# DLRM tower: embedding gathers, two pairwise interaction layers, top MLP

A Trainium2 kernel in raw Bass, and a series of changes to it. Each change is traced through the code, then its result is given.

The kernel handles 8 batch tiles of 128 rows as 64 groups, each group covering four embedding dimensions. Pool gathers a tile's 32 field rows into one half of `emb`; TensorE transposes a group into `xt_ps`, ScalarE copies it to `xt`, and the sync engine spreads it through the DRAM scratch `x_rows` into `x_here`, `z` and `z_far`. VectorE forms the pair products, which are split into high and low parts and multiplied by `w0` into `c_ps`; the result times `w1` fills PSUM banks that ScalarE and Pool, or VectorE alone, scale by `xs` and add up. Each engine runs its own stream with a software pipeline one to two groups deep, and counted semaphores order every hand-over. After the loop the pooled sums and the dense features go through a three-layer MLP to `y_sb`.

## The inputs

The reference program's inputs, by name, type and shape:

~~~text
dense_ctx: float32 [1024, 16]
ids: int32 [1024, 32]
tbl_0: float32 [12500, 32]
tbl_1: float32 [1000, 32]
tbl_2: float32 [1250, 32]
tbl_3: float32 [125000, 32]
tbl_4: float32 [1250, 32]
tbl_5: float32 [125000, 32]
tbl_6: float32 [1000, 32]
tbl_7: float32 [12500, 32]
tbl_8: float32 [125000, 32]
tbl_9: float32 [1250, 32]
tbl_10: float32 [12500, 32]
tbl_11: float32 [1250, 32]
tbl_12: float32 [1000, 32]
tbl_13: float32 [1250, 32]
tbl_14: float32 [1000, 32]
tbl_15: float32 [125000, 32]
tbl_16: float32 [1250, 32]
tbl_17: float32 [1250, 32]
tbl_18: float32 [1250, 32]
tbl_19: float32 [12500, 32]
tbl_20: float32 [1000, 32]
tbl_21: float32 [1000, 32]
tbl_22: float32 [1250, 32]
tbl_23: float32 [1000, 32]
tbl_24: float32 [1250, 32]
tbl_25: float32 [1000, 32]
tbl_26: float32 [125000, 32]
tbl_27: float32 [1250, 32]
tbl_28: float32 [125000, 32]
tbl_29: float32 [12500, 32]
tbl_30: float32 [1250, 32]
tbl_31: float32 [12500, 32]
W_top1: float32 [272, 512]
b_top1: float32 [512]
W_top2: float32 [512, 256]
b_top2: float32 [256]
W_top3: float32 [256, 1]
L0_rec_filter_0: float32 [1, 1024, 128]
L0_rec_filter_1: float32 [1, 4096, 128]
~~~

## The kernel

This version passes the check below.

~~~python
import concourse.bass as bass
from concourse import mybir
from contextlib import ExitStack
F32 = mybir.dt.float32
F32R = mybir.dt.float32r
U32 = mybir.dt.uint32
ALU = mybir.AluOpType
ACT = mybir.ActivationFunctionType
AX = mybir.AxisListType
P = 128
BATCH, FIELDS, DIM = 1024, 32, 32
TILES = BATCH // P
N1, N2 = 128, 128
DENSE = 16
HID1, HID2 = 512, 256
HALF = BATCH // 2
STEPS = 4
GROUPS = TILES * DIM // STEPS
GROUPS_PER_TILE = DIM // STEPS
COLS = STEPS * P
OFFSETS = FIELDS // 2 + 1
PAIRS = FIELDS * (FIELDS // 2) + FIELDS // 2
FULL = FIELDS * (FIELDS // 2) // P
CHUNKS = FULL + 1
ORDER = [0, 1, 2, 4, 3]
ZCOLS = FULL * P
LOADS = 6
BANKS = FIELDS * N2 // 512
HPB = 512 // N2
SLOTS = STEPS * BANKS
PATTERN = ['SVSSVSVS', 'VSVSVSVS', 'SVSSVSVS', 'VSVSVSVS']
OWNER = "".join(PATTERN)
S_BANKS, V_BANKS = OWNER.count("S"), OWNER.count("V")
S_MOST = max(p.count("S") for p in PATTERN)
RING_S, RING_V = 2, 4
V_AHEAD = RING_V * HPB
TREE = [p.count("S") - 2 for p in PATTERN]
GATHERS_BY = [5, 5, 5, 6, 6, 5, 0, 0]
def count(per_group, g, event):
    pair, odd = g
    return pair * (2 * per_group) + (odd * per_group + event + 1)
def flat(g):
    return g[0] * 2 + g[1]
def is_first(g):
    return isinstance(g[0], int) and flat(g) == 0
def tile_of(group, most=TILES - 1):
    tile = group >> 3
    return tile if isinstance(tile, int) else tile.with_bounds(min_val=0, max_val=most)
def later(g, n):
    return (g[0], g[1] + n)
def own(s):
    return OWNER[:s].count(OWNER[s]), OWNER[s - s % BANKS:s].count(OWNER[s])
def dlrm_tower(nc, ids, dense, tables, w_top1, b_top1, w_top2, b_top2, w_top3, w0_a, w0_b, w1,
               x_rows, out):
    ctx = ExitStack()
    with ctx:
        def sb(name, shape, dt=F32):
            return ctx.enter_context(nc.sbuf_tensor(name, shape, dt))
        def pb(name):
            return ctx.enter_context(nc.psum_tensor(name, [P, 512], F32))
        def sem(name):
            return ctx.enter_context(nc.semaphore(name))
        ids_sb = sb("ids_sb", [P, TILES, FIELDS], mybir.dt.int32)
        index = sb("index", [P, 2, FIELDS], mybir.dt.int32)
        emb = sb("emb", [P, 2, FIELDS, DIM])
        emb_d = emb[:, :, :, :].rearrange("p t f d -> p t d f")
        xe = sb("xe", [P, STEPS, FIELDS])
        xt = sb("xt", [P, P])
        x_here = sb("x_here", [P, COLS])
        xs = sb("xs", [P, 2, STEPS, FIELDS])
        z = sb("z", [P, FULL, COLS])
        z_far = sb("z_far", [P, P])
        z_hi = sb("z_hi", [P, 2, COLS], F32R)
        z_lo = sb("z_lo", [P, 2, COLS], F32R)
        w0_sb = sb("w0_sb", [P, 2, FULL + STEPS, N1])
        w0_sum = sb("w0_sum", [P, FULL + STEPS, N1])
        w0_hi = sb("w0_hi", [P, FULL + STEPS, N1], F32R)
        w0_lo = sb("w0_lo", [P, FULL + STEPS, N1], F32R)
        w1_hi = sb("w1_hi", [P, FIELDS * N2], F32R)
        w1_lo = sb("w1_lo", [P, FIELDS * N2], F32R)
        p_hi = sb("p_hi", [P, 2, COLS], F32R)
        p_lo = sb("p_lo", [P, 2, COLS], F32R)
        scaled = sb("scaled", [P, 2, S_MOST * 512])
        part_s = sb("part_s", [P, 2, STEPS, 2, N2])
        part_v = sb("part_v", [P, 2, STEPS, 2, N2])
        parts = sb("parts", [P, STEPS, 2, N2])
        cur2 = sb("cur2", [P, STEPS, N2])
        sum1 = sb("sum1", [P, TILES, COLS])
        sum2 = sb("sum2", [P, TILES + 1, STEPS * N2])
        ident = sb("ident", [P, P])
        wt1 = sb("wt1", [P, 3, HID1])
        wt2 = sb("wt2", [P, HID1 // P, HID2])
        wt3 = sb("wt3", [P, HID2 // P])
        bt1 = sb("bt1", [P, HID1 // P])
        bt2 = sb("bt2", [P, HID2 // P])
        dense_sb = sb("dense_sb", [P, TILES, DENSE])
        h0 = sb("h0", [P, 3, BATCH])
        y_sb = sb("y_sb", [1, BATCH])
        z2 = sb("z2", [P, TILES, N2])
        flat_scaled = scaled[:, :, :].rearrange("p a n -> p (a n)")
        w1_sb = flat_scaled[:, 0:FIELDS * N2]
        h1 = [emb[:, :, :, :].rearrange("p t f d -> p (t f d)").rearrange("p (o b) -> p o b", b=HALF),
              z[:, :, :]]
        h2 = sb("h2", [P, HID2 // P, BATCH])
        xt_ps = pb("xt_ps")
        c_ps = pb("c_ps")
        gs_ps = [pb(f"gs_ps{i}") for i in range(RING_S)]
        gv_ps = [pb(f"gv_ps{i}") for i in range(RING_V)]
        g_ps = [*gs_ps, *gv_ps]
        index0_in = sem("index0_in")
        ids_in = sem("ids_in")
        w0_in = sem("w0_in")
        w1_in = sem("w1_in")
        mlp_in = sem("mlp_in")
        out_done = sem("out_done")
        ident_ready = sem("ident_ready")
        index_ready = sem("index_ready")
        gathered = sem("gathered")
        w0_zeroed = sem("w0_zeroed")
        w0_summed = sem("w0_summed")
        w0_hi_ready = sem("w0_hi_ready")
        w0_ready = sem("w0_ready")
        w1_hi_ready = sem("w1_hi_ready")
        w1_ready = sem("w1_ready")
        xe_ready = sem("xe_ready")
        xt_made = sem("xt_made")
        xt_ready = sem("xt_ready")
        x_rows_out = sem("x_rows_out")
        x_in = sem("x_in")
        xs_ready = sem("xs_ready")
        z_ready = sem("z_ready")
        z_hi_ready = sem("z_hi_ready")
        z_lo_ready = sem("z_lo_ready")
        chunk_done = sem("chunk_done")
        p_hi_ready = sem("p_hi_ready")
        p_lo_ready = sem("p_lo_ready")
        sum1_done = sem("sum1_done")
        gs_ready = sem("gs_ready")
        gv_ready = sem("gv_ready")
        gs_free = sem("gs_free")
        added = sem("added")
        tree = sem("tree")
        folded = sem("folded")
        parts_ready = sem("parts_ready")
        cur2_ready = sem("cur2_ready")
        sum2_done = sem("sum2_done")
        z2_ready = sem("z2_ready")
        z1_ready = sem("z1_ready")
        dense_t = sem("dense_t")
        dense_ready = sem("dense_ready")
        z2_t = sem("z2_t")
        h0_ready = sem("h0_ready")
        m1_done = sem("m1_done")
        h1_ready = sem("h1_ready")
        m2_done = sem("m2_done")
        h2_ready = sem("h2_ready")
        m3_done = sem("m3_done")
        y_ready = sem("y_ready")
        PAIRS_LOOPED = GROUPS // 2 - 1
        block = ctx.enter_context(nc.Block())
        @block.sync
        def _(sp):
            def spread_x(g):
                sp.wait_ge(xt_ready, count(1, g, 0))
                for turn in range(2):
                    rows = x_rows[turn * FIELDS:(turn + 1) * FIELDS, :].rearrange("f (c b) -> c f b", b=P)
                    sp.dma_start(rows, xt[:, :]).then_inc(x_rows_out, 16)
                sp.wait_ge(x_rows_out, count(2 * 16, g, 2 * 16 - 1))
                def rows_from(field, step):
                    return bass.AP(x_rows.tensor, x_rows.offset + field * COLS,
                                   [[step * COLS, P // FIELDS], [COLS, FIELDS], [1, COLS]])
                sp.dma_start(x_here[:, :], rows_from(0, 0)).then_inc(x_in, 16)
                for q in range(FULL):
                    sp.dma_start(z[:, q, :], rows_from(q * P // FIELDS, 1)).then_inc(x_in, 16)
                sp.dma_start(z_far[:, :], bass.AP(x_rows.tensor, x_rows.offset + FIELDS // 2 * COLS,
                                                  [[P, STEPS], [COLS, FIELDS], [1, P]])).then_inc(x_in, 16)
            sp.dma_start(index[:, 0, :], ids[0:P, :]).then_inc(index0_in, 16)
            sp.dma_start(ids_sb[:, :, :], ids.rearrange("(t p) f -> p t f", p=P)).then_inc(ids_in, 16)
            sp.wait_ge(w0_zeroed, 1)
            sp.dma_start(w0_sb[:, 0, 0:FULL, :],
                         w0_a[0:ZCOLS, :].rearrange("(c p) n -> p c n", p=P)).then_inc(w0_in, 16)
            sp.dma_start(w0_sb[FIELDS:P, 1, 0, :], w0_b[FIELDS:P, :]).then_inc(w0_in, 16)
            sp.dma_start(w0_sb[:, 1, 1:FULL, :],
                         w0_b[P:ZCOLS, :].rearrange("(c p) n -> p c n", p=P)).then_inc(w0_in, 16)
            for c in range(STEPS):
                rows = slice(c * FIELDS, c * FIELDS + PAIRS - ZCOLS)
                sp.dma_start(w0_sb[rows, 0, FULL + c, :], w0_a[ZCOLS:PAIRS, :]).then_inc(w0_in, 16)
                sp.dma_start(w0_sb[rows, 1, FULL + c, :], w0_b[ZCOLS:PAIRS, :]).then_inc(w0_in, 16)
            sp.dma_start(w1_sb.rearrange("p (h n) -> p h n", n=N2),
                         w1.rearrange("(h m) n -> m h n", m=N1)).then_inc(w1_in, 16)
            sp.dma_start(dense_sb[:, :, :], dense.rearrange("(t p) k -> p t k", p=P)).then_inc(mlp_in, 16)
            sp.dma_start(wt1[:, 0:2, :], w_top1[0:2 * P, :].rearrange("(a p) n -> p a n", p=P)).then_inc(mlp_in, 16)
            sp.dma_start(wt1[0:DENSE, 2, :], w_top1[2 * P:2 * P + DENSE, :]).then_inc(mlp_in, 16)
            sp.dma_start(wt2[:, :, :], w_top2.rearrange("(a p) n -> p a n", p=P)).then_inc(mlp_in, 16)
            sp.dma_start(wt3[:, :], w_top3).then_inc(mlp_in, 16)
            sp.dma_start(bt1[:, :], b_top1).then_inc(mlp_in, 16)
            sp.dma_start(bt2[:, :], b_top2).then_inc(mlp_in, 16)
            for g in ((0, 0), (0, 1)):
                spread_x(g)
            with sp.Fori(0, PAIRS_LOOPED) as pair:
                for par in range(2):
                    spread_x((pair, 2 + par))
            sp.wait_ge(y_ready, 2)
            sp.dma_start(out.rearrange("b n -> n b"), y_sb[:, :]).then_inc(out_done, 16)
            sp.wait_ge(out_done, 16)
        MLP_IN = 7 * 16
        def chunk(k):
            return z_far[:, :] if ORDER[k] == FULL else z[:, ORDER[k], :]
        @block.gpsimd
        def _(pool):
            def take_index(tile, buf, after):
                pool.wait_ge(gathered, after)
                pool.tensor_copy(index[:, buf, :], ids_sb[:, bass.ds(tile, 1), :].rearrange("p a f -> p (a f)"))\
                    .then_inc(index_ready, 1)
            def gather(field, buf):
                pool.indirect_dma_start(
                    out=emb[:, buf, field, :], out_offset=None, in_=tables[field],
                    in_offset=bass.IndirectOffsetOnAxis(ap=index[:, buf, field:field + 1].bitcast(U32), axis=0),
                ).then_inc(gathered, 16)
            def add_up(pair, group, c):
                g = pair * (2 * GROUPS_PER_TILE) + group
                buf, banks = scaled[:, c % 2, :], PATTERN[c].count("S")
                here = g * S_BANKS + RING_S + sum(p.count("S") for p in PATTERN[:c])
                done = g * sum(TREE) + sum(TREE[:c])
                pool.wait_ge(gs_free, here + 4)
                pool.tensor_tensor(buf[:, 0:1024], buf[:, 0:1024], buf[:, 1024:2048], ALU.add).then_inc(tree, 1)
                pool.wait_ge(tree, done + 1)
                pool.tensor_tensor(buf[:, 0:512], buf[:, 0:512], buf[:, 512:1024], ALU.add).then_inc(tree, 1)
                for b in range(4, banks):
                    pool.wait_ge(gs_free, here + b + 1)
                    pool.wait_ge(tree, done + b - 2)
                    pool.tensor_tensor(buf[:, 0:512], buf[:, 0:512], buf[:, b * 512:(b + 1) * 512],
                                       ALU.add).then_inc(tree, 1)
                if c == 0:
                    pool.wait_ge(parts_ready, g + 1)
                pool.wait_ge(tree, done + banks - 2)
                to = part_s[:, group % 2, c, :, :].rearrange("p a n -> p (a n)")
                pool.tensor_tensor(to, buf[:, 0:256], buf[:, 256:512], ALU.add).then_inc(folded, 1)
            def two_tiles(pair, last):
                for odd in range(2):
                    more = not (last and odd)
                    for gt in range(GROUPS_PER_TILE):
                        if more and gt == 0:
                            tile = pair * 2 + odd
                            pool.wait_ge(xs_ready, tile * GROUPS_PER_TILE + 1)
                            take_index(tile + 1, 1 - odd, tile * (FIELDS * 16) + FIELDS * 16)
                            pool.wait_ge(index_ready, tile + 1)
                        add_up(pair, odd * GROUPS_PER_TILE + gt, 0)
                        if more:
                            at = sum(GATHERS_BY[:gt])
                            for field in range(at, at + GATHERS_BY[gt]):
                                gather(field, 1 - odd)
                        for c in range(1, STEPS):
                            add_up(pair, odd * GROUPS_PER_TILE + gt, c)
            pool.memset(ident[:, :], 0.0).then_inc(ident_ready, 1)
            pool.wait_ge(ident_ready, 1)
            pool.affine_select(out=ident[:, :], in_=ident[:, :], compare_op=ALU.not_equal, fill=1.0,
                               base=0, pattern=[[-1, P]], channel_multiplier=1).then_inc(ident_ready, 1)
            pool.memset(part_s[:, :, :, :, :], 0.0).then_inc(folded, 2)
            pool.wait_ge(index0_in, 16)
            for field in range(FIELDS):
                gather(field, 0)
            pool.wait_ge(ids_in, 16)
            with pool.Fori(0, TILES // 2 - 1) as pair:
                two_tiles(pair, False)
            two_tiles(TILES // 2 - 1, True)
        T_SLOT, XT_COPY_SLOT = 17, 18
        HI_SLOT = [2, 6, 8, 10, 14]
        LO_SLOT = [3, 7, 9, 13, 16]
        M_SLOT = [7, 10, 12, 17, 19]
        P_HI_SLOT, P_LO_SLOT = 21, 25
        XE_SLOT, XS_SLOT = 13, 9
        SUM1_SLOT = 29
        Z_SLOT = [0, 4, 5, 10, 12]
        Z2_SLOT, Z1_SLOT, Z2_T_SLOT, H0_SLOT = [3, 22], 27, 20, 23
        JOIN_SLOT = [9, 14, 19]
        @block.scalar
        def _(act):
            def wait_xe(g):
                act.wait_ge(gathered, tile_of(flat(g)) * (FIELDS * 16) + FIELDS * 16)
            def copy_xe(g):
                tile, d = tile_of(flat(g)), (flat(g) & (GROUPS_PER_TILE - 1)) * STEPS
                src = emb_d[:, bass.ds(tile & 1, 1), bass.ds(d, STEPS), :].rearrange("p a d f -> p (a d) f")
                act.activation(xe[:, :, :], src, ACT.Copy).then_inc(xe_ready, 1)
            def copy_xt(g):
                act.wait_ge(xt_made, count(1, g, 0))
                if not is_first(g):
                    act.wait_ge(z_lo_ready, count(CHUNKS, g, -1))
                act.activation(xt[:, :], xt_ps[:, 0:P], ACT.Copy).then_inc(xt_ready, 1)
            def copy_xs(g, buf):
                tile, d = tile_of(flat(g)), (flat(g) & (GROUPS_PER_TILE - 1)) * STEPS
                src = emb_d[:, bass.ds(tile & 1, 1), bass.ds(d, STEPS), :].rearrange("p a d f -> p (a d) f")
                act.activation(xs[:, buf, :, :], src, ACT.Copy).then_inc(xs_ready, 1)
            def high(g, k, buf):
                src = chunk(k)
                cols = src.shape[1]
                act.wait_ge(z_ready, count(CHUNKS, g, k))
                if not (is_first(g) and k < 2):
                    act.wait_ge(chunk_done, count(CHUNKS, g, k - 2))
                act.activation(z_hi[:, buf, 0:cols], src, ACT.Copy).then_inc(z_hi_ready, 1)
            def relu_high(g, buf):
                act.wait_ge(chunk_done, count(CHUNKS, g, CHUNKS - 1))
                act.activation(p_hi[:, buf, :], c_ps[:, :], ACT.Relu).then_inc(p_hi_ready, 1)
            def scale_bank(g, s):
                c, q = s // BANKS, s % BANKS
                i, at = own(s)
                if at == 0:
                    act.wait_ge(folded, count(STEPS, g, c))
                act.wait_ge(gs_ready, count(S_BANKS, g, i))
                bank = gs_ps[(g[1] % 2 * S_BANKS + i) % RING_S]
                for j in range(HPB):
                    h = q * HPB + j
                    last = act.activation(scaled[:, c % 2, (at * HPB + j) * N2:(at * HPB + j + 1) * N2],
                                          bank[:, j * N2:(j + 1) * N2], ACT.Copy,
                                          scale=xs[:, g[1] % 2, c, h:h + 1])
                last.then_inc(gs_free, 1)
            def features(a):
                act.wait_ge(z2_t, a + 1)
                act.activation(h0[:, 1, a * HALF:(a + 1) * HALF], xt_ps[:, :], ACT.Copy).then_inc(h0_ready, 1)
            def period(g, layer1, prepare):
                nxt, par = later(g, 1), g[1]
                act.wait_ge(xs_ready, count(1, g, 0))
                for s in range(SLOTS):
                    if prepare and s == XE_SLOT:
                        act.wait_ge(xt_made, count(1, nxt, 0))
                        wait_xe(later(g, 2))
                    if layer1:
                        if s == XS_SLOT:
                            act.wait_ge(added, V_AHEAD + count(V_BANKS * HPB, g, -1))
                        for k in range(CHUNKS):
                            if s == HI_SLOT[k]:
                                high(nxt, k, ((1 - par) * CHUNKS + k) % 2)
                        if s == P_HI_SLOT:
                            relu_high(nxt, 1 - par)
                    if OWNER[s] == "S":
                        scale_bank(g, s)
                    if not layer1 and s == H0_SLOT:
                        features(0)
                    if prepare and s == XE_SLOT:
                        copy_xe(later(g, 2))
                    if prepare and s == XT_COPY_SLOT:
                        copy_xt(later(g, 2))
                    if layer1 and s == XS_SLOT:
                        copy_xs(nxt, 1 - par)
            act.wait_ge(w0_summed, 1)
            act.activation(w0_hi[:, :, :], w0_sum[:, :, :], ACT.Copy).then_inc(w0_hi_ready, 1)
            act.wait_ge(w1_in, 16)
            act.activation(w1_hi[:, :], w1_sb, ACT.Copy).then_inc(w1_hi_ready, 1)
            for a in range(2):
                act.wait_ge(dense_t, a + 1)
                act.activation(h0[0:DENSE, 2, a * HALF:(a + 1) * HALF], g_ps[a][0:DENSE, :], ACT.Copy)\
                    .then_inc(dense_ready, 1)
            zero = (0, 0)
            wait_xe(zero)
            copy_xe(zero)
            copy_xt(zero)
            copy_xs(zero, 0)
            copy_xe((0, 1))
            for k in range(CHUNKS):
                high(zero, k, k % 2)
            copy_xt((0, 1))
            relu_high(zero, 0)
            act.wait_ge(w1_ready, 1)
            with act.Fori(0, PAIRS_LOOPED) as pair:
                for par in range(2):
                    period((pair, par), True, True)
            period((PAIRS_LOOPED, 0), True, False)
            period((PAIRS_LOOPED, 1), False, False)
            for a in range(2):
                cols = slice(a * HALF, (a + 1) * HALF)
                if a:
                    features(a)
                for o in range(HID1 // P):
                    act.wait_ge(m1_done, a * (HID1 // P) + o + 1)
                    act.activation(h1[a][:, o, :], gv_ps[o][:, :], ACT.Relu, bias=bt1[:, o:o + 1]).then_inc(h1_ready, 1)
                for o in range(HID2 // P):
                    act.wait_ge(m2_done, a * (HID2 // P) + o + 1)
                    act.activation(h2[:, o, cols], gs_ps[o][:, :], ACT.Relu, bias=bt2[:, o:o + 1]).then_inc(h2_ready, 1)
                act.wait_ge(m3_done, a + 1)
                act.activation(y_sb[:, cols], c_ps[0:1, :], ACT.Copy).then_inc(y_ready, 1)
        @block.vector
        def _(dve):
            def product(g, k):
                if k == 0:
                    dve.wait_ge(x_in, count(16 * LOADS, g, 16 * LOADS - 1))
                here = xt[:, :] if ORDER[k] == FULL else x_here[:, :]
                dve.tensor_tensor(chunk(k), here, chunk(k), ALU.mult).then_inc(z_ready, 1)
            def low(g, k, buf):
                src = chunk(k)
                cols = src.shape[1]
                dve.wait_ge(z_hi_ready, count(CHUNKS, g, k))
                dve.tensor_tensor(z_lo[:, buf, 0:cols], src, z_hi[:, buf, 0:cols].bitcast(F32),
                                  ALU.subtract).then_inc(z_lo_ready, 1)
            def relu_low(g, buf):
                dve.wait_ge(p_hi_ready, count(1, g, 0))
                dve.scalar_tensor_tensor(out=p_lo[:, buf, :], in0=c_ps[:, :], scalar=0.0,
                                         in1=p_hi[:, buf, :].bitcast(F32), op0=ALU.max, op1=ALU.subtract)\
                    .then_inc(p_lo_ready, 1)
            def add_sum1(g):
                if not (is_first(g)):
                    dve.wait_ge(sum1_done, count(1, g, -1))
                total = sum1[:, bass.ds(tile_of(flat(g)), 1), :].rearrange("p a n -> p (a n)")
                dve.scalar_tensor_tensor(out=total, in0=c_ps[:, :], scalar=0.0, in1=total,
                                         op0=ALU.max, op1=ALU.add).then_inc(sum1_done, 1)
            def scale_and_add(g, s):
                c, q = s // BANKS, s % BANKS
                i, at = own(s)
                dve.wait_ge(gv_ready, count(V_BANKS, g, i))
                bank = gv_ps[(g[1] % 2 * V_BANKS + i) % RING_V]
                for j in range(HPB):
                    h = q * HPB + j
                    src, run = bank[:, j * N2:(j + 1) * N2], part_v[:, g[1] % 2, c, j % 2, :]
                    by = xs[:, g[1] % 2, c, h:h + 1]
                    if at == 0 and j < 2:
                        op = dve.tensor_scalar(run, src, by, None, ALU.mult)
                    else:
                        dve.wait_ge(added, V_AHEAD + count(V_BANKS * HPB, g, i * HPB + j - 2))
                        op = dve.scalar_tensor_tensor(out=run, in0=src, scalar=by, in1=run,
                                                      op0=ALU.mult, op1=ALU.add)
                    op.then_inc(added, 1)
            def join(g, stage):
                buf = (g[1] + 1) % 2
                if stage == 0:
                    dve.wait_ge(folded, count(STEPS, g, 0) + 1)
                    dve.wait_ge(added, V_AHEAD + count(V_BANKS * HPB, g, -1))
                    dve.tensor_tensor(parts[:, :, :, :], part_v[:, buf, :, :, :], part_s[:, buf, :, :, :],
                                      ALU.add).then_inc(parts_ready, 1)
                if stage == 1:
                    dve.wait_ge(parts_ready, count(1, g, 0) + 1)
                    dve.tensor_tensor(cur2[:, :, :], parts[:, :, 0, :], parts[:, :, 1, :], ALU.add)\
                        .then_inc(cur2_ready, 1)
                if stage == 2:
                    dve.wait_ge(cur2_ready, count(1, g, 0))
                    dve.wait_ge(sum2_done, count(1, g, 0))
                    tile = tile_of(flat(g) + GROUPS_PER_TILE - 1, TILES)
                    total = sum2[:, bass.ds(tile, 1), :].rearrange("p a n -> p (a n)")
                    dve.scalar_tensor_tensor(out=total, in0=cur2[:, :, :].rearrange("p c n -> p (c n)"), scalar=0.0,
                                             in1=total, op0=ALU.max, op1=ALU.add).then_inc(sum2_done, 1)
            def sum_z2(first, last):
                return dve.tensor_reduce(z2[:, first:last, :],
                                         sum2[:, 1 + first:1 + last, :].rearrange("p t (c n) -> p t n c", n=N2),
                                         AX.X, ALU.add)
            def sum_z1(first, last):
                return dve.tensor_reduce(h0[:, 0, first * P:last * P].rearrange("p (t b) -> p t b", b=P),
                                         sum1[:, first:last, :].rearrange("p t (c b) -> p t b c", b=P), AX.X, ALU.add)
            def period(g, layer1):
                nxt, par = later(g, 1), g[1]
                dve.wait_ge(xs_ready, count(1, g, 0))
                dve.wait_ge(parts_ready, count(1, g, 0))
                for s in range(SLOTS):
                    if layer1:
                        for k in range(CHUNKS):
                            if s == Z_SLOT[k]:
                                product(nxt, k)
                            if s == LO_SLOT[k]:
                                low(nxt, k, ((1 - par) * CHUNKS + k) % 2)
                        if s == P_LO_SLOT:
                            relu_low(nxt, 1 - par)
                        if s == SUM1_SLOT:
                            add_sum1(nxt)
                    for stage in range(3):
                        if s == JOIN_SLOT[stage]:
                            join(g, stage)
                    if not layer1:
                        if s == Z2_SLOT[0]:
                            dve.wait_ge(sum2_done, GROUPS)
                            sum_z2(0, TILES // 2).then_inc(z2_ready, 1)
                        if s == Z2_SLOT[1]:
                            sum_z2(TILES // 2, TILES - 1)
                        if s == Z1_SLOT:
                            dve.wait_ge(sum1_done, GROUPS)
                            sum_z1(0, TILES // 2).then_inc(z1_ready, 1)
                    if OWNER[s] == "V":
                        scale_and_add(g, s)
            dve.memset(w0_sb[:, :, :, :], 0.0).then_inc(w0_zeroed, 1)
            dve.memset(part_v[:, :, :, :, :], 0.0).then_inc(added, V_AHEAD)
            dve.memset(parts[:, :, :, :], 0.0).then_inc(parts_ready, 1)
            dve.memset(sum1[:, :, :], 0.0).then_inc(gs_free, RING_S)
            dve.memset(sum2[:, :, :], 0.0).then_inc(sum2_done, 1)
            dve.wait_ge(w0_in, (3 + 2 * STEPS) * 16)
            dve.tensor_tensor(w0_sum[:, :, :], w0_sb[:, 0, :, :], w0_sb[:, 1, :, :], ALU.add).then_inc(w0_summed, 1)
            dve.wait_ge(w0_hi_ready, 1)
            dve.tensor_tensor(w0_lo[:, :, :], w0_sum[:, :, :], w0_hi[:, :, :].bitcast(F32), ALU.subtract)\
                .then_inc(w0_ready, 1)
            dve.wait_ge(w1_hi_ready, 1)
            dve.tensor_tensor(w1_lo[:, :], w1_sb, w1_hi[:, :].bitcast(F32), ALU.subtract).then_inc(w1_ready, 1)
            zero = (0, 0)
            product(zero, 0)
            for k in range(CHUNKS):
                if k + 1 < CHUNKS:
                    product(zero, k + 1)
                low(zero, k, k % 2)
            relu_low(zero, 0)
            add_sum1(zero)
            with dve.Fori(0, PAIRS_LOOPED) as pair:
                for par in range(2):
                    period((pair, par), True)
            period((PAIRS_LOOPED, 0), True)
            period((PAIRS_LOOPED, 1), False)
            sum_z1(TILES // 2, TILES).then_inc(z1_ready, 1)
            for stage in range(3):
                join((PAIRS_LOOPED, 2), stage)
            dve.wait_ge(sum2_done, GROUPS + 2)
            sum_z2(TILES - 1, TILES).then_inc(z2_ready, 1)
        @block.tensor
        def _(pe):
            def transpose_x(g):
                pe.wait_ge(xe_ready, count(1, g, 0))
                if not is_first(g):
                    pe.wait_ge(xt_ready, count(1, g, -1))
                pe.transpose(xt_ps[:, 0:P], xe[:, :, :].rearrange("p c f -> p (c f)"), ident[:, :]).then_inc(xt_made, 1)
            def multiply_chunk(g, k, buf):
                if k == 0 and not is_first(g):
                    pe.wait_ge(sum1_done, count(1, g, -1))
                pe.wait_ge(z_lo_ready, count(CHUNKS, g, k))
                for n, (w, x) in enumerate(((w0_hi, z_hi), (w0_hi, z_lo), (w0_lo, z_hi))):
                    if ORDER[k] == FULL:
                        for c in range(STEPS):
                            last = pe.matmul(c_ps[:, c * P:(c + 1) * P], w[:, FULL + c, :], x[:, buf, 0:P],
                                             start=False, stop=False)
                    else:
                        last = pe.matmul(c_ps[:, :], w[:, ORDER[k], :], x[:, buf, :],
                                         start=(k == 0 and n == 0), stop=(k == CHUNKS - 1 and n == 2))
                last.then_inc(chunk_done, 1)
            def g_bank(g, s):
                c, q, (i, _) = s // BANKS, s % BANKS, own(s)
                if OWNER[s] == "V":
                    pe.wait_ge(added, count(V_BANKS * HPB, g, (i + 1) * HPB - 1))
                    to, ready = gv_ps[(g[1] % 2 * V_BANKS + i) % RING_V][:, :], gv_ready
                else:
                    pe.wait_ge(gs_free, count(S_BANKS, g, i))
                    to, ready = gs_ps[(g[1] % 2 * S_BANKS + i) % RING_S][:, :], gs_ready
                hi, lo = (p[:, g[1] % 2, c * P:(c + 1) * P] for p in (p_hi, p_lo))
                w_hi, w_lo = (w[:, q * 512:(q + 1) * 512] for w in (w1_hi, w1_lo))
                pe.matmul(to, hi, w_hi, start=True, stop=False)
                pe.matmul(to, hi, w_lo, start=False, stop=False)
                pe.matmul(to, lo, w_hi, start=False, stop=True).then_inc(ready, 1)
            def transpose_z2(a):
                pe.wait_ge(z2_ready, a + 1)
                if a:
                    pe.wait_ge(h0_ready, a)
                for t in range(TILES // 2):
                    last = pe.transpose(xt_ps[:, t * P:(t + 1) * P], z2[:, a * TILES // 2 + t, :], ident[:, :])
                last.then_inc(z2_t, 1)
            def period(g, layer1, prepare):
                nxt, par = later(g, 1), g[1]
                pe.wait_ge(p_lo_ready, count(1, g, 0))
                for s in range(SLOTS):
                    if layer1:
                        for k in range(CHUNKS):
                            if s == M_SLOT[k]:
                                multiply_chunk(nxt, k, ((1 - par) * CHUNKS + k) % 2)
                    if prepare and s == T_SLOT:
                        transpose_x(later(g, 2))
                    if not layer1 and s == Z2_T_SLOT:
                        transpose_z2(0)
                    g_bank(g, s)
            pe.wait_ge(ident_ready, 2)
            pe.wait_ge(mlp_in, MLP_IN)
            for a in range(2):
                for t in range(TILES // 2):
                    last = pe.transpose(g_ps[a][0:DENSE, t * P:(t + 1) * P], dense_sb[:, a * TILES // 2 + t, :],
                                        ident[:, :])
                last.then_inc(dense_t, 1)
            for g in ((0, 0), (0, 1)):
                transpose_x(g)
            pe.wait_ge(w0_ready, 1)
            for k in range(CHUNKS):
                multiply_chunk((0, 0), k, k % 2)
            pe.wait_ge(w1_ready, 1)
            pe.wait_ge(dense_ready, 2)
            with pe.Fori(0, PAIRS_LOOPED) as pair:
                for par in range(2):
                    period((pair, par), True, True)
            period((PAIRS_LOOPED, 0), True, False)
            period((PAIRS_LOOPED, 1), False, False)
            for a in range(2):
                cols = slice(a * HALF, (a + 1) * HALF)
                if a:
                    transpose_z2(a)
                pe.wait_ge(z1_ready, a + 1)
                pe.wait_ge(h0_ready, a + 1)
                for o in range(HID1 // P):
                    if a:
                        pe.wait_ge(h1_ready, o + 1)
                    elif o == 0:
                        pe.wait_ge(added, V_AHEAD + GROUPS * V_BANKS * HPB)
                    to, w = gv_ps[o][:, :], slice(o * P, (o + 1) * P)
                    pe.matmul(to, wt1[0:DENSE, 2, w], h0[0:DENSE, 2, cols], start=True, stop=False)
                    pe.matmul(to, wt1[:, 0, w], h0[:, 0, cols], start=False, stop=False)
                    pe.matmul(to, wt1[:, 1, w], h0[:, 1, cols], start=False, stop=True).then_inc(m1_done, 1)
                if a == 0:
                    pe.wait_ge(gs_free, GROUPS * S_BANKS + RING_S)
                for o in range(HID2 // P):
                    if a:
                        pe.wait_ge(h2_ready, o + 1)
                    for k in range(HID1 // P):
                        if o == 0:
                            pe.wait_ge(h1_ready, a * (HID1 // P) + k + 1)
                        last = pe.matmul(gs_ps[o][:, :], wt2[:, k, o * P:(o + 1) * P], h1[a][:, k, :],
                                         start=(k == 0), stop=(k == HID1 // P - 1))
                    last.then_inc(m2_done, 1)
                if a:
                    pe.wait_ge(y_ready, a)
                for k in range(HID2 // P):
                    pe.wait_ge(h2_ready, a * (HID2 // P) + k + 1)
                    last = pe.matmul(c_ps[0:1, :], wt3[:, k:k + 1], h2[:, k, cols],
                                     start=(k == 0), stop=(k == HID2 // P - 1))
                last.then_inc(m3_done, 1)
def kernel(**inputs):
    import numpy as np
    import concourse.bacc as bacc
    from concourse.bass_utils import run_bass_kernel_spmd
    nc = bacc.Bacc("TRN2", target_bir_lowering=False, num_devices=1)
    arrays = {}
    def dram(name, a):
        a = np.ascontiguousarray(a)
        arrays[name] = a
        return nc.dram_tensor(name, a.shape, mybir.dt.from_np(a.dtype), kind="ExternalInput").ap()
    w0 = np.asarray(inputs["L0_rec_filter_0"])[0]
    pairs = [(h, (h + k) % FIELDS) for k in range(OFFSETS) for h in range(FIELDS)][:PAIRS]
    ids = dram("ids", inputs["ids"])
    dense = dram("dense_ctx", inputs["dense_ctx"])
    tables = [dram(f"tbl_{f}", inputs[f"tbl_{f}"]) for f in range(FIELDS)]
    w_top1, w_top2 = dram("W_top1", inputs["W_top1"]), dram("W_top2", inputs["W_top2"])
    b_top1, b_top2, w_top3 = (
        dram(n, np.asarray(inputs[n]).reshape(-1, P).T) for n in ("b_top1", "b_top2", "W_top3"))
    w0_a = dram("w0_a", w0[np.array([h * FIELDS + m for h, m in pairs])])
    w0_b = dram("w0_b", w0[np.array([m * FIELDS + h for h, m in pairs])])
    w1 = dram("w1", np.asarray(inputs["L0_rec_filter_1"])[0])
    x_rows = nc.dram_tensor("x_rows", (2 * FIELDS, COLS), F32, kind="Internal").ap()
    out = nc.dram_tensor("y", (BATCH, 1), F32, kind="ExternalOutput").ap()
    dlrm_tower(nc, ids, dense, tables, w_top1, b_top1, w_top2, b_top2, w_top3, w0_a, w0_b, w1,
               x_rows, out)
    r = run_bass_kernel_spmd(nc, [arrays], core_ids=[0])
    return r.results[0]["y"]
~~~

## The check

Each version is built for the chip and then run in the instruction-level simulator with its race detector on. The run must end, and the outputs must be finite and agree with the reference within bounds. A version can fail by a data race (a PSUM bank conflict among them), a semaphore race, a deadlock, NaN or inf, wrong values, a read of memory that it has not written, or a refusal by the build. The simulator fills memory that was never written with NaN and refuses most reads of bytes that still belong to an earlier tile.

## Change 1, to the kernel above

~~~diff
--- before.py
+++ after.py
@@ -35,7 +35,7 @@
 RING_S, RING_V = 2, 4
 V_AHEAD = RING_V * HPB
 TREE = [p.count("S") - 2 for p in PATTERN]
-GATHERS_BY = [5, 5, 5, 6, 6, 5, 0, 0]
+LOOKUP_STEPS = (GROUPS_PER_TILE - 2) * STEPS
 def count(per_group, g, event):
     pair, odd = g
     return pair * (2 * per_group) + (odd * per_group + event + 1)
@@ -245,13 +245,13 @@
                             pool.wait_ge(xs_ready, tile * GROUPS_PER_TILE + 1)
                             take_index(tile + 1, 1 - odd, tile * (FIELDS * 16) + FIELDS * 16)
                             pool.wait_ge(index_ready, tile + 1)
-                        add_up(pair, odd * GROUPS_PER_TILE + gt, 0)
-                        if more:
-                            at = sum(GATHERS_BY[:gt])
-                            for field in range(at, at + GATHERS_BY[gt]):
-                                gather(field, 1 - odd)
-                        for c in range(1, STEPS):
+                        for c in range(STEPS):
                             add_up(pair, odd * GROUPS_PER_TILE + gt, c)
+                            if more:
+                                start = FIELDS * (gt * STEPS + c) // LOOKUP_STEPS
+                                end = FIELDS * (gt * STEPS + c + 1) // LOOKUP_STEPS
+                                for field in range(start, min(end, FIELDS)):
+                                    gather(field, 1 - odd)
             pool.memset(ident[:, :], 0.0).then_inc(ident_ready, 1)
             pool.wait_ge(ident_ready, 1)
             pool.affine_select(out=ident[:, :], in_=ident[:, :], compare_op=ALU.not_equal, fill=1.0,
~~~

The change spreads the Pool engine's gathers for the next tile over the steps, issuing a computed range of fields after every `add_up` instead of a block after each group's first. Two things are to be checked: whether the `start`/`end` ranges issue each field exactly once per tile, and whether the last gather is issued without depending on ScalarE work that follows the `wait_xe` needing it.

`LOOKUP_STEPS` is (8 − 2) · 4 = 24. With n = `gt * STEPS + c` running from 0 to 31 in a tile, step n takes fields 32n // 24 up to 32(n + 1) // 24. Each `end` is the next `start`, the first `start` is 0, and n = 23 covers fields 30 and 31. From n = 24 on, `start` is at least 32 while `min(end, FIELDS)` is 32, so the range is empty. Each field is issued once, and 32 · 16 = 512 is what `wait_xe` and `take_index` count per tile. All of them still follow the tile's `xs_ready` wait, so ScalarE has finished reading the half of `emb` that they overwrite.

The next tile is first needed by `wait_xe(later(g, 2))` in ScalarE's period gt = 6, slot 13. The last gathers follow `add_up` for gt = 5, c = 3, whose `gs_free` threshold is 18g + 2 + 14 + 4: the initial 2 and every S bank through group gt = 5, all scaled in ScalarE's period 5. The c = 0 wait `parts_ready` ≥ g + 1 needs VectorE's join of period 4, and `tree` counts Pool's own adds. Nothing there waits for period 6, so no circle closes.

Verdict: it passes the check.

Result: the version passed the check.

## Change 2, on top of change 1

~~~diff
--- before.py
+++ after.py
@@ -65,11 +65,11 @@
         emb = sb("emb", [P, 2, FIELDS, DIM])
         emb_d = emb[:, :, :, :].rearrange("p t f d -> p t d f")
         xe = sb("xe", [P, STEPS, FIELDS])
-        xt = sb("xt", [P, P])
-        x_here = sb("x_here", [P, COLS])
+        xt = sb("xt", [P, 2, P])
+        x_here = sb("x_here", [P, 2, COLS])
         xs = sb("xs", [P, 2, STEPS, FIELDS])
-        z = sb("z", [P, FULL, COLS])
-        z_far = sb("z_far", [P, P])
+        z = sb("z", [P, 2, FULL, COLS])
+        z_far = sb("z_far", [P, 2, P])
         z_hi = sb("z_hi", [P, 2, COLS], F32R)
         z_lo = sb("z_lo", [P, 2, COLS], F32R)
         w0_sb = sb("w0_sb", [P, 2, FULL + STEPS, N1])
@@ -100,7 +100,7 @@
         flat_scaled = scaled[:, :, :].rearrange("p a n -> p (a n)")
         w1_sb = flat_scaled[:, 0:FIELDS * N2]
         h1 = [emb[:, :, :, :].rearrange("p t f d -> p (t f d)").rearrange("p (o b) -> p o b", b=HALF),
-              z[:, :, :]]
+              z[:, 0, :, :]]
         h2 = sb("h2", [P, HID2 // P, BATCH])
         xt_ps = pb("xt_ps")
         c_ps = pb("c_ps")
@@ -162,18 +162,20 @@
         def _(sp):
             def spread_x(g):
                 sp.wait_ge(xt_ready, count(1, g, 0))
+                par = g[1] % 2
                 for turn in range(2):
-                    rows = x_rows[turn * FIELDS:(turn + 1) * FIELDS, :].rearrange("f (c b) -> c f b", b=P)
-                    sp.dma_start(rows, xt[:, :]).then_inc(x_rows_out, 16)
+                    rows = x_rows[par, turn * FIELDS:(turn + 1) * FIELDS, :].rearrange("f (c b) -> c f b", b=P)
+                    sp.dma_start(rows, xt[:, par, :]).then_inc(x_rows_out, 16)
                 sp.wait_ge(x_rows_out, count(2 * 16, g, 2 * 16 - 1))
                 def rows_from(field, step):
-                    return bass.AP(x_rows.tensor, x_rows.offset + field * COLS,
+                    return bass.AP(x_rows.tensor, x_rows.offset + (par * 2 * FIELDS + field) * COLS,
                                    [[step * COLS, P // FIELDS], [COLS, FIELDS], [1, COLS]])
-                sp.dma_start(x_here[:, :], rows_from(0, 0)).then_inc(x_in, 16)
+                sp.dma_start(x_here[:, par, :], rows_from(0, 0)).then_inc(x_in, 16)
                 for q in range(FULL):
-                    sp.dma_start(z[:, q, :], rows_from(q * P // FIELDS, 1)).then_inc(x_in, 16)
-                sp.dma_start(z_far[:, :], bass.AP(x_rows.tensor, x_rows.offset + FIELDS // 2 * COLS,
-                                                  [[P, STEPS], [COLS, FIELDS], [1, P]])).then_inc(x_in, 16)
+                    sp.dma_start(z[:, par, q, :], rows_from(q * P // FIELDS, 1)).then_inc(x_in, 16)
+                far = x_rows.offset + (par * 2 * FIELDS + FIELDS // 2) * COLS
+                sp.dma_start(z_far[:, par, :], bass.AP(x_rows.tensor, far, [[P, STEPS], [COLS, FIELDS], [1, P]]))\
+                    .then_inc(x_in, 16)
             sp.dma_start(index[:, 0, :], ids[0:P, :]).then_inc(index0_in, 16)
             sp.dma_start(ids_sb[:, :, :], ids.rearrange("(t p) f -> p t f", p=P)).then_inc(ids_in, 16)
             sp.wait_ge(w0_zeroed, 1)
@@ -204,8 +206,8 @@
             sp.dma_start(out.rearrange("b n -> n b"), y_sb[:, :]).then_inc(out_done, 16)
             sp.wait_ge(out_done, 16)
         MLP_IN = 7 * 16
-        def chunk(k):
-            return z_far[:, :] if ORDER[k] == FULL else z[:, ORDER[k], :]
+        def chunk(par, k):
+            return z_far[:, par, :] if ORDER[k] == FULL else z[:, par, ORDER[k], :]
         @block.gpsimd
         def _(pool):
             def take_index(tile, buf, after):
@@ -284,15 +286,15 @@
                 act.activation(xe[:, :, :], src, ACT.Copy).then_inc(xe_ready, 1)
             def copy_xt(g):
                 act.wait_ge(xt_made, count(1, g, 0))
-                if not is_first(g):
-                    act.wait_ge(z_lo_ready, count(CHUNKS, g, -1))
-                act.activation(xt[:, :], xt_ps[:, 0:P], ACT.Copy).then_inc(xt_ready, 1)
+                if not (isinstance(g[0], int) and flat(g) < 2):
+                    act.wait_ge(z_lo_ready, count(CHUNKS, g, -CHUNKS - 1))
+                act.activation(xt[:, g[1] % 2, :], xt_ps[:, 0:P], ACT.Copy).then_inc(xt_ready, 1)
             def copy_xs(g, buf):
                 tile, d = tile_of(flat(g)), (flat(g) & (GROUPS_PER_TILE - 1)) * STEPS
                 src = emb_d[:, bass.ds(tile & 1, 1), bass.ds(d, STEPS), :].rearrange("p a d f -> p (a d) f")
                 act.activation(xs[:, buf, :, :], src, ACT.Copy).then_inc(xs_ready, 1)
             def high(g, k, buf):
-                src = chunk(k)
+                src = chunk(g[1] % 2, k)
                 cols = src.shape[1]
                 act.wait_ge(z_ready, count(CHUNKS, g, k))
                 if not (is_first(g) and k < 2):
@@ -356,9 +358,9 @@
             copy_xt(zero)
             copy_xs(zero, 0)
             copy_xe((0, 1))
+            copy_xt((0, 1))
             for k in range(CHUNKS):
                 high(zero, k, k % 2)
-            copy_xt((0, 1))
             relu_high(zero, 0)
             act.wait_ge(w1_ready, 1)
             with act.Fori(0, PAIRS_LOOPED) as pair:
@@ -383,10 +385,11 @@
             def product(g, k):
                 if k == 0:
                     dve.wait_ge(x_in, count(16 * LOADS, g, 16 * LOADS - 1))
-                here = xt[:, :] if ORDER[k] == FULL else x_here[:, :]
-                dve.tensor_tensor(chunk(k), here, chunk(k), ALU.mult).then_inc(z_ready, 1)
+                par = g[1] % 2
+                here = xt[:, par, :] if ORDER[k] == FULL else x_here[:, par, :]
+                dve.tensor_tensor(chunk(par, k), here, chunk(par, k), ALU.mult).then_inc(z_ready, 1)
             def low(g, k, buf):
-                src = chunk(k)
+                src = chunk(g[1] % 2, k)
                 cols = src.shape[1]
                 dve.wait_ge(z_hi_ready, count(CHUNKS, g, k))
                 dve.tensor_tensor(z_lo[:, buf, 0:cols], src, z_hi[:, buf, 0:cols].bitcast(F32),
@@ -628,7 +631,7 @@
     w0_a = dram("w0_a", w0[np.array([h * FIELDS + m for h, m in pairs])])
     w0_b = dram("w0_b", w0[np.array([m * FIELDS + h for h, m in pairs])])
     w1 = dram("w1", np.asarray(inputs["L0_rec_filter_1"])[0])
-    x_rows = nc.dram_tensor("x_rows", (2 * FIELDS, COLS), F32, kind="Internal").ap()
+    x_rows = nc.dram_tensor("x_rows", (2, 2 * FIELDS, COLS), F32, kind="Internal").ap()
     out = nc.dram_tensor("y", (BATCH, 1), F32, kind="ExternalOutput").ap()
     dlrm_tower(nc, ids, dense, tables, w_top1, b_top1, w_top2, b_top2, w_top3, w0_a, w0_b, w1,
                x_rows, out)
~~~

The change gives `xt`, `x_here`, `z`, `z_far` and `x_rows` a second half chosen by group parity, and copies `xt` for a group earlier. Two things are to be checked: whether all SBUF tensors together fit in the usable bytes of a partition, and whether `x_in` reaching the threshold in `product` means that all six loads of that group have landed.

Per partition, the doubled `xt`, `x_here`, `z` and `z_far` take 1,024 + 4,096 + 16,384 + 1,024 = 22,528 bytes. Of the other tensors allocated before `h2`, the gather, `xs`, `z_hi`/`z_lo` and `p_hi`/`p_lo` group takes 27,392, the `w0` and `w1` tensors 53,248, `scaled` to `cur2` 43,008, `sum1` and `sum2` 34,816, and `ident` to `z2` 31,776. The total is 212,768, and `ctx` holds them all until the end. The Trainium skill's page "SBUF — State Buffer" leaves 224 − 16 = 208 KiB, or 212,992 bytes. At most 224 bytes remain, and `h2` asks for 2 · 1,024 · 4 = 8,192. It does not fit.

`copy_xt` for group g + 1 now waits for `z_lo_ready` 5g, the lows of group g − 1. `spread_x` waits on `xt_ready` and `x_rows_out`, never on `x_in`, yet both groups' loads raise that one semaphore. In the prologue `copy_xt((0, 1))` now precedes the `high` calls, so a total of 96 no longer identifies group 0's six loads. That second fault concerns running; allocation stops the build before any instruction is traced.

Verdict: the build refuses it.

Result: the version was refused by the build.

~~~text
AssertionError: ran out of SBUF while allocating tensor h2 (dt.float32[128, 2, 1024]); need 8192B, have 0B (base=229344, top=229344)
  line 636, in kernel: dlrm_tower(nc, ids, dense, tables, w_top1, b_top1, w_top2, b_top2, w_top3, w0_a, w0_b, w1,
  line 104, in dlrm_tower: h2 = sb("h2", [P, HID2 // P, BATCH])
  line 58, in sb: return ctx.enter_context(nc.sbuf_tensor(name, shape, dt))
~~~

## Change 3, on top of change 1

~~~diff
--- before.py
+++ after.py
@@ -65,11 +65,11 @@
         emb = sb("emb", [P, 2, FIELDS, DIM])
         emb_d = emb[:, :, :, :].rearrange("p t f d -> p t d f")
         xe = sb("xe", [P, STEPS, FIELDS])
-        xt = sb("xt", [P, P])
-        x_here = sb("x_here", [P, COLS])
+        xt = sb("xt", [P, 2, P])
+        x_here = sb("x_here", [P, 2, COLS])
         xs = sb("xs", [P, 2, STEPS, FIELDS])
-        z = sb("z", [P, FULL, COLS])
-        z_far = sb("z_far", [P, P])
+        z = sb("z", [P, 2, FULL, COLS])
+        z_far = sb("z_far", [P, 2, P])
         z_hi = sb("z_hi", [P, 2, COLS], F32R)
         z_lo = sb("z_lo", [P, 2, COLS], F32R)
         w0_sb = sb("w0_sb", [P, 2, FULL + STEPS, N1])
@@ -100,7 +100,7 @@
         flat_scaled = scaled[:, :, :].rearrange("p a n -> p (a n)")
         w1_sb = flat_scaled[:, 0:FIELDS * N2]
         h1 = [emb[:, :, :, :].rearrange("p t f d -> p (t f d)").rearrange("p (o b) -> p o b", b=HALF),
-              z[:, :, :]]
+              z[:, 0, :, :]]
         h2 = sb("h2", [P, HID2 // P, BATCH])
         xt_ps = pb("xt_ps")
         c_ps = pb("c_ps")
@@ -162,18 +162,20 @@
         def _(sp):
             def spread_x(g):
                 sp.wait_ge(xt_ready, count(1, g, 0))
+                par = g[1] % 2
                 for turn in range(2):
-                    rows = x_rows[turn * FIELDS:(turn + 1) * FIELDS, :].rearrange("f (c b) -> c f b", b=P)
-                    sp.dma_start(rows, xt[:, :]).then_inc(x_rows_out, 16)
+                    rows = x_rows[par, turn * FIELDS:(turn + 1) * FIELDS, :].rearrange("f (c b) -> c f b", b=P)
+                    sp.dma_start(rows, xt[:, par, :]).then_inc(x_rows_out, 16)
                 sp.wait_ge(x_rows_out, count(2 * 16, g, 2 * 16 - 1))
                 def rows_from(field, step):
-                    return bass.AP(x_rows.tensor, x_rows.offset + field * COLS,
+                    return bass.AP(x_rows.tensor, x_rows.offset + (par * 2 * FIELDS + field) * COLS,
                                    [[step * COLS, P // FIELDS], [COLS, FIELDS], [1, COLS]])
-                sp.dma_start(x_here[:, :], rows_from(0, 0)).then_inc(x_in, 16)
+                sp.dma_start(x_here[:, par, :], rows_from(0, 0)).then_inc(x_in, 16)
                 for q in range(FULL):
-                    sp.dma_start(z[:, q, :], rows_from(q * P // FIELDS, 1)).then_inc(x_in, 16)
-                sp.dma_start(z_far[:, :], bass.AP(x_rows.tensor, x_rows.offset + FIELDS // 2 * COLS,
-                                                  [[P, STEPS], [COLS, FIELDS], [1, P]])).then_inc(x_in, 16)
+                    sp.dma_start(z[:, par, q, :], rows_from(q * P // FIELDS, 1)).then_inc(x_in, 16)
+                far = x_rows.offset + (par * 2 * FIELDS + FIELDS // 2) * COLS
+                sp.dma_start(z_far[:, par, :], bass.AP(x_rows.tensor, far, [[P, STEPS], [COLS, FIELDS], [1, P]]))\
+                    .then_inc(x_in, 16)
             sp.dma_start(index[:, 0, :], ids[0:P, :]).then_inc(index0_in, 16)
             sp.dma_start(ids_sb[:, :, :], ids.rearrange("(t p) f -> p t f", p=P)).then_inc(ids_in, 16)
             sp.wait_ge(w0_zeroed, 1)
@@ -195,6 +197,7 @@
             sp.dma_start(wt3[:, :], w_top3).then_inc(mlp_in, 16)
             sp.dma_start(bt1[:, :], b_top1).then_inc(mlp_in, 16)
             sp.dma_start(bt2[:, :], b_top2).then_inc(mlp_in, 16)
+            sp.wait_ge(w0_summed, 1)
             for g in ((0, 0), (0, 1)):
                 spread_x(g)
             with sp.Fori(0, PAIRS_LOOPED) as pair:
@@ -204,8 +207,8 @@
             sp.dma_start(out.rearrange("b n -> n b"), y_sb[:, :]).then_inc(out_done, 16)
             sp.wait_ge(out_done, 16)
         MLP_IN = 7 * 16
-        def chunk(k):
-            return z_far[:, :] if ORDER[k] == FULL else z[:, ORDER[k], :]
+        def chunk(par, k):
+            return z_far[:, par, :] if ORDER[k] == FULL else z[:, par, ORDER[k], :]
         @block.gpsimd
         def _(pool):
             def take_index(tile, buf, after):
@@ -284,15 +287,15 @@
                 act.activation(xe[:, :, :], src, ACT.Copy).then_inc(xe_ready, 1)
             def copy_xt(g):
                 act.wait_ge(xt_made, count(1, g, 0))
-                if not is_first(g):
-                    act.wait_ge(z_lo_ready, count(CHUNKS, g, -1))
-                act.activation(xt[:, :], xt_ps[:, 0:P], ACT.Copy).then_inc(xt_ready, 1)
+                if not (isinstance(g[0], int) and flat(g) < 2):
+                    act.wait_ge(z_lo_ready, count(CHUNKS, g, -CHUNKS - 1))
+                act.activation(xt[:, g[1] % 2, :], xt_ps[:, 0:P], ACT.Copy).then_inc(xt_ready, 1)
             def copy_xs(g, buf):
                 tile, d = tile_of(flat(g)), (flat(g) & (GROUPS_PER_TILE - 1)) * STEPS
                 src = emb_d[:, bass.ds(tile & 1, 1), bass.ds(d, STEPS), :].rearrange("p a d f -> p (a d) f")
                 act.activation(xs[:, buf, :, :], src, ACT.Copy).then_inc(xs_ready, 1)
             def high(g, k, buf):
-                src = chunk(k)
+                src = chunk(g[1] % 2, k)
                 cols = src.shape[1]
                 act.wait_ge(z_ready, count(CHUNKS, g, k))
                 if not (is_first(g) and k < 2):
@@ -356,9 +359,9 @@
             copy_xt(zero)
             copy_xs(zero, 0)
             copy_xe((0, 1))
+            copy_xt((0, 1))
             for k in range(CHUNKS):
                 high(zero, k, k % 2)
-            copy_xt((0, 1))
             relu_high(zero, 0)
             act.wait_ge(w1_ready, 1)
             with act.Fori(0, PAIRS_LOOPED) as pair:
@@ -383,10 +386,11 @@
             def product(g, k):
                 if k == 0:
                     dve.wait_ge(x_in, count(16 * LOADS, g, 16 * LOADS - 1))
-                here = xt[:, :] if ORDER[k] == FULL else x_here[:, :]
-                dve.tensor_tensor(chunk(k), here, chunk(k), ALU.mult).then_inc(z_ready, 1)
+                par = g[1] % 2
+                here = xt[:, par, :] if ORDER[k] == FULL else x_here[:, par, :]
+                dve.tensor_tensor(chunk(par, k), here, chunk(par, k), ALU.mult).then_inc(z_ready, 1)
             def low(g, k, buf):
-                src = chunk(k)
+                src = chunk(g[1] % 2, k)
                 cols = src.shape[1]
                 dve.wait_ge(z_hi_ready, count(CHUNKS, g, k))
                 dve.tensor_tensor(z_lo[:, buf, 0:cols], src, z_hi[:, buf, 0:cols].bitcast(F32),
@@ -628,7 +632,7 @@
     w0_a = dram("w0_a", w0[np.array([h * FIELDS + m for h, m in pairs])])
     w0_b = dram("w0_b", w0[np.array([m * FIELDS + h for h, m in pairs])])
     w1 = dram("w1", np.asarray(inputs["L0_rec_filter_1"])[0])
-    x_rows = nc.dram_tensor("x_rows", (2 * FIELDS, COLS), F32, kind="Internal").ap()
+    x_rows = nc.dram_tensor("x_rows", (2, 2 * FIELDS, COLS), F32, kind="Internal").ap()
     out = nc.dram_tensor("y", (BATCH, 1), F32, kind="ExternalOutput").ap()
     dlrm_tower(nc, ids, dense, tables, w_top1, b_top1, w_top2, b_top2, w_top3, w0_a, w0_b, w1,
                x_rows, out)
~~~

The change gives `xt`, `x_here`, `z`, `z_far` and `x_rows` parity halves, copies `xt` earlier, and makes the sync engine wait on `w0_summed` before its first `spread_x`. Two things are to be checked: whether `x_in` reaching the threshold in `product` means that all six loads of that group have landed, and whether all SBUF tensors together fit in a partition's usable bytes.

`product(zero, 0)` waits for `x_in` ≥ 96, six loads of 16. `copy_xt((0, 1))` now stands ahead of the `high` loop and waits only on `xt_made`, so `spread_x((0, 1))` can start before group 0 is consumed. `spread_x` waits on `xt_ready` and `x_rows_out`, never on `x_in`, and the new `w0_summed` wait precedes both calls. Twelve loads of two groups feed one count. The Trainium skill's page "DMA: Bandwidth & Descriptors" says that a later DMA's early completions can fill such a count; 96 does not identify group 0's loads.

That fault belongs to the run, and the build comes first. `xt`, `x_here`, `z` and `z_far` now take 22,528 bytes per partition. The other tensors allocated ahead of `h2` take 190,240: 80,640 for gather buffers, splits and weights, 43,008 for `scaled` to `cur2`, 34,816 for the sums, 31,776 for `ident` to `z2`. Of about 208 KiB usable, 212,768 bytes are gone. `h2` needs 8,192 and at most about 200 are left, so its allocation is refused.

Verdict: the build refuses it.

Result: the version was refused by the build.

~~~text
AssertionError: ran out of SBUF while allocating tensor h2 (dt.float32[128, 2, 1024]); need 8192B, have 0B (base=229344, top=229344)
  line 637, in kernel: dlrm_tower(nc, ids, dense, tables, w_top1, b_top1, w_top2, b_top2, w_top3, w0_a, w0_b, w1,
  line 104, in dlrm_tower: h2 = sb("h2", [P, HID2 // P, BATCH])
  line 58, in sb: return ctx.enter_context(nc.sbuf_tensor(name, shape, dt))
~~~
